# A change to a kernel

A Trainium2 kernel in Tile for eight cores. Each change is traced through the code before it is run; then its result is given, and at the end why.

## The inputs

From the reference program:

~~~python
kernel_name = 'mk_perceiver_d1_seqx_r2_eb7e4a'
~~~

The reference program's inputs, by name, type and shape, before any split over the cores:

~~~text
x: bfloat16 [8, 64, 512]
ctx_1024: bfloat16 [8, 1601, 512]
L0_xattn_Wq: bfloat16 [512, 512]
L0_xattn_bq: bfloat16 [512]
L0_xattn_Wkv: bfloat16 [512, 1024]
L0_xattn_bkv: bfloat16 [1024]
L0_xattn_Wproj: bfloat16 [512, 512]
L0_xattn_bproj: bfloat16 [512]
L0_attn_WQ: bfloat16 [16, 512, 64]
L0_attn_WK: bfloat16 [16, 512, 64]
L0_attn_WV_down: bfloat16 [16, 512, 64]
L0_attn_WV_up: bfloat16 [16, 64, 512]
L0_ffn_Wg: bfloat16 [512, 8]
L0_ffn_bg: bfloat16 [8]
L0_ffn_W1: bfloat16 [8, 512, 2048]
L0_ffn_b1: bfloat16 [8, 2048]
L0_ffn_W2: bfloat16 [8, 2048, 512]
L0_ffn_b2: bfloat16 [8, 512]
~~~

## The kernel

This version passes the check below.

~~~python
from concourse import mybir
import concourse.bass as bass
BF = mybir.dt.bfloat16
F32 = mybir.dt.float32
I32 = mybir.dt.int32
ALU = mybir.AluOpType
ACT = mybir.ActivationFunctionType
AX = mybir.AxisListType
GROUPS = [list(range(8))]
RANKS = ("core_a", "core_b", "hbm")
FMIN = -3.4028234663852886e38
LN_EXP_SET = 6
DEN_LO, DEN_HI = 1e-30, 1e35
def input_shard_spec():
    return {
        "x": (RANKS, None, None),
        "ctx_1024": (RANKS, None, None),
        "L0_ffn_W1": (RANKS, None, None),
        "L0_ffn_W2": (RANKS, None, None),
        "L0_ffn_b1": (RANKS, None),
        "L0_ffn_b2": (RANKS, None),
    }
def kernel(tc, ins, outs):
    nc = tc.nc
    V, S, G, T, SP = nc.vector, nc.scalar, nc.gpsimd, nc.tensor, nc.sync
    KG = [(1536, 1, 65), (0, 4, 128), (512, 4, 128), (1024, 4, 128)]
    with (
        tc.tile_pool(name="one", bufs=1) as one,
        tc.tile_pool(name="work", bufs=2) as work,
        tc.tile_pool(name="ps_a", bufs=2, space=bass.MemoryType.PSUM) as psa,
        tc.tile_pool(name="ps_b", bufs=2, space=bass.MemoryType.PSUM) as psb,
        tc.tile_pool(name="ps_c", bufs=2, space=bass.MemoryType.PSUM) as psc,
        tc.tile_pool(name="ps_d", bufs=1, space=bass.MemoryType.PSUM) as psd,
    ):
        def sb(name, shape, dt=BF):
            return one.tile(shape, dt, name=name)
        def wk_(name, shape, dt=BF):
            return work.tile(shape, dt, name=name, bufs=2 if name == "cT" else 1)
        def pa(shape, dt=F32):
            return psa.tile(shape, dt, name="pa")
        def pb(shape, dt=F32):
            return psb.tile(shape, dt, name="pb")
        def pc(shape, dt=F32):
            return psc.tile(shape, dt, name="pc")
        def row(ap):
            return ap.rearrange("(o c) -> o c", o=1)
        S.add_instruction(mybir.InstLoadActFuncSet(name=nc.get_next_instruction_name(), act_func_set_id=LN_EXP_SET, engine=mybir.EngineType.Activation, ins=[], outs=[]))
        ctx = ins["ctx_1024"][0]
        Wkv = ins["L0_xattn_Wkv"].rearrange("(k p) c -> p k c", p=128)
        ctx_sb = [sb(f"ctx{g}", [kw, nt, 512]) for g, (_, nt, kw) in enumerate(KG)]
        def load_ctx(g):
            r0, nt, kw = KG[g]
            SP.dma_start(out=ctx_sb[g][:], in_=ctx[r0:r0 + nt * kw, :].rearrange("(p t) d -> p t d", t=nt))
        wk = sb("wk", [128, 4, 512])
        wv = sb("wv", [128, 4, 512])
        wq = sb("wq", [128, 4, 512])
        bq = sb("bq", [1, 512])
        x_sb = sb("x_sb", [64, 512])
        bpj = sb("bpj", [64, 512])
        load_ctx(0)
        SP.dma_start(out=x_sb[:], in_=ins["x"][0])
        load_ctx(1)
        for h in range(2):
            SP.dma_start(out=wk[:, :, 256 * h:256 * h + 256], in_=Wkv[:, :, 256 * h:256 * h + 256])
        SP.dma_start(out=wq[:], in_=ins["L0_xattn_Wq"].rearrange("(k p) c -> p k c", p=128))
        SP.dma_start(out=bq[:], in_=row(ins["L0_xattn_bq"]))
        SP.dma_start(out=wv[:], in_=Wkv[:, :, 512:1024])
        load_ctx(2)
        load_ctx(3)
        wp = sb("wp", [128, 4, 512])
        SP.dma_start(out=wp[:], in_=ins["L0_xattn_Wproj"].rearrange("(k p) c -> p k c", p=128))
        SP.dma_start(out=bpj[:], in_=row(ins["L0_xattn_bproj"]).to_broadcast([64, 512]))
        bvT = sb("bvT", [128, 4])
        SP.dma_start(out=bvT[:], in_=ins["L0_xattn_bkv"][512:1024].rearrange("(k p) -> p k", p=128))
        def headw(name, key):
            t = one.tile([128, 4, 16, 64], BF, name=name, tag=name)
            for k in range(4):
                SP.dma_start(out=t[:, k], in_=ins[key].rearrange("n (k p) d -> k p n d", k=4)[k])
            return t
        wU = sb("wU", [128, 8, 512])
        SP.dma_start(out=wU[:], in_=ins["L0_attn_WV_up"].rearrange("(q h) d e -> (h d) q e", h=2))
        wK = headw("wK", "L0_attn_WK")
        wQ = headw("wQ", "L0_attn_WQ")
        wD = headw("wD", "L0_attn_WV_down")
        wg = sb("wg", [128, 4, 8])
        SP.dma_start(out=wg[:], in_=ins["L0_ffn_Wg"].rearrange("(k p) e -> p k e", k=4))
        bg = sb("bg", [64, 8])
        SP.dma_start(out=bg[:], in_=row(ins["L0_ffn_bg"]).to_broadcast([64, 8]))
        w1 = sb("w1", [128, 4, 2048])
        SP.dma_start(out=w1[:], in_=ins["L0_ffn_W1"][0].rearrange("(k p) h -> p k h", k=4))
        b1 = sb("b1", [128, 16])
        SP.dma_start(out=b1[:], in_=ins["L0_ffn_b1"][0].rearrange("(p k) -> p k", k=16))
        b2 = sb("b2", [1, 512])
        SP.dma_start(out=b2[:], in_=ins["L0_ffn_b2"][:, :])
        w2 = sb("w2", [128, 16, 512])
        SP.dma_start(out=w2[:], in_=ins["L0_ffn_W2"][0].rearrange("(p k) c -> p k c", k=16))
        ident = sb("ident", [128, 128])
        G.memset(ident[:], 0.0)
        G.affine_select(out=ident[:], in_=ident[:], compare_op=ALU.not_equal, fill=1.0, base=0, pattern=[[-1, 128]], channel_multiplier=1)
        qb = sb("qb", [128, 4, 256])
        V.memset(qb[:], 0.0)
        ones1 = sb("ones1", [1, 128])
        G.memset(ones1[:], 1.0)
        eps = sb("eps", [128, 1], F32)
        G.memset(eps[:], 1e-5)
        va = []
        for g, (_, nt, kw) in enumerate(KG):
            t = sb(f"va{g}", [kw, nt, 16, 33])
            G.memset(t[:, :, :, 32:33], 1.0)
            va.append(t)
        def ln_stats(src, n, tag):
            st = sb(tag + "_st", [n, 6], F32)
            V.bn_stats(out=st[:], in_=src)
            mv = sb(tag + "_mv", [n, 2], F32)
            V.bn_aggr(out=mv[:], in_=st[:])
            return mv
        def rsqrt(out, src, bias=0.0):
            n = src.shape[0]
            S.activation(out, src, ACT.Ln, bias=eps[0:n])
            S.activation(out, out, ACT.Exp, scale=-0.5, bias=bias)
        mv1 = ln_stats(x_sb[:], 64, "ln1")
        r1 = sb("r1", [64, 1], F32)
        rsqrt(r1[:], mv1[:, 1:2])
        xn1 = sb("xn1", [64, 512])
        V.tensor_scalar(out=xn1[:], in0=x_sb[:], scalar1=mv1[:, 0:1], scalar2=r1[:], op0=ALU.subtract, op1=ALU.mult)
        xn1T = sb("xn1T", [128, 4, 64])
        def q_proj():
            xps = pa([128, 4, 64], BF)
            for k in range(4):
                T.transpose(xps[:, k, :], xn1[:, k * 128:(k + 1) * 128], ident[0:64, 0:64])
            V.tensor_copy(xn1T[:], xps[:])
            qps = pb([128, 4, 64])
            for m in range(4):
                for k in range(4):
                    T.matmul(qps[:, m, :], wq[:, k, m * 128:(m + 1) * 128], xn1T[:, k, :], start=(m == 0 and k == 0), stop=False, skip_group_check=True)
                T.matmul(qps[:, m, :], bq[:, m * 128:(m + 1) * 128], ones1[:, 0:64], start=False, stop=True, skip_group_check=True)
            for j in range(4):
                V.tensor_copy(qb[32 * j:32 * j + 32, :, 64 * j:64 * j + 64], qps[32 * j:32 * j + 32])
        scale = 32 ** -0.5
        kT = [sb(f"kT{g}", [128, 4, nt * kw]) for g, (_, nt, kw) in enumerate(KG)]
        av = psd.tile([128, 2, 512], F32, name="av")
        def scores(g, t, negmax=None):
            _, nt, kw = KG[g]
            pt = work.tile([128, 8, 2, 64], BF, name="pt", bufs=3)
            for hf in range(2):
                ps = pc([128, 512])
                for i in range(2):
                    m = hf * 2 + i
                    T.matmul(ps[0:kw, i * 256:(i + 1) * 256], kT[g][:, m, t * kw:(t + 1) * kw], qb[:, m, :],
                             start=(i == 0), stop=True, skip_group_check=True)
                if negmax is not None:
                    sel, mT = negmax
                    for i in range(4):
                        T.matmul(ps[0:kw, i * 128:(i + 1) * 128], sel[:, hf * 4 + i, 0:kw], mT[:], start=False, stop=True, skip_group_check=True)
                S.activation(pt[0:kw, :, hf, :], ps[0:kw].rearrange("p (q n) -> p q n", n=64), ACT.Exp, scale=scale)
            return pt
        def attend(g, t, pt, first, last):
            kw = KG[g][2]
            for pr in range(8):
                b, q = pr // 4, pr % 4
                T.matmul(av[:, b, q * 66:q * 66 + 66], pt[0:kw, pr].rearrange("p h n -> p (h n)"), va[g][0:kw, t, pr::8, :],
                         start=(first and q == 0), stop=last, skip_group_check=True)
        pending = []
        for g, (_, nt, kw) in enumerate(KG):
            c = ctx_sb[g]
            cT = wk_("cT", [128, 4, 4, 128])
            for t in range(nt):
                ps = pa([128, 4, 128], BF)
                for k in range(4):
                    T.transpose(ps[:, k, 0:kw], c[:, t, k * 128:(k + 1) * 128], ident[0:kw, 0:kw])
                V.tensor_copy(cT[:, :, t, 0:kw], ps[:, :, 0:kw])
            n = nt * kw
            for m in range(4):
                ps = pb([128, 512])
                for k in range(4):
                    rhs = cT[:, k, :, :].rearrange("p t c -> p (t c)")[:, 0:n]
                    T.matmul(ps[:, 0:n], wk[:, k, m * 128:(m + 1) * 128], rhs, start=(k == 0), stop=(k == 3))
                (V.tensor_copy if m % 2 == 0 else S.copy)(kT[g][:, m, :], ps[:, 0:n])
            if g == 0:
                q_proj()
            for t in range(nt):
                ps = pb([128, 512])
                for k in range(4):
                    T.matmul(ps[0:kw, :], cT[:, k, t, 0:kw], wv[:, k, :], start=(k == 0), stop=(k == 3))
                V.tensor_copy(va[g][:, t, :, 0:32], ps[0:kw].rearrange("p (h d) -> p h d", d=32))
                pending.append((g, t, scores(g, t)))
                if len(pending) > 1:
                    pg, ptt, ppt = pending.pop(0)
                    attend(pg, ptt, ppt, pg == 0, False)
        pg, ptt, ppt = pending.pop(0)
        attend(pg, ptt, ppt, False, True)
        ln8 = sb("ln8", [128, 1], F32)
        G.memset(ln8[:], -2.0794415416798357)
        identf = sb("identf", [128, 128], F32)
        G.tensor_copy(identf[:], ident[:])
        mean1 = sb("mean1", [128, 128])
        G.memset(mean1[:], 1.0 / 512)
        blk = sb("blk", [128, 128])
        G.memset(blk[:], 0.0)
        G.memset(blk[0:64, 0:64], 1.0)
        G.memset(blk[64:128, 64:128], 1.0)
        blkf = sb("blkf", [128, 2], F32)
        G.tensor_copy(blkf[:], blk[:, 63:65])
        eye = sb("eye", [128, 64])
        maskT = sb("maskT", [128, 8, 64])
        G.memset(eye[:], 0.0)
        G.memset(maskT[:], 0.0)
        for h in range(2):
            hs = slice(64 * h, 64 * h + 64)
            G.affine_select(out=eye[hs], in_=eye[hs], compare_op=ALU.not_equal, fill=1.0, base=0, pattern=[[1, 64]], channel_multiplier=-1)
            G.affine_select(out=maskT[hs], in_=maskT[hs], compare_op=ALU.is_ge, fill=-1e30, base=0, pattern=[[0, 8], [-1, 64]], channel_multiplier=1)
        qk = sb("qk", [128, 8, 128])
        G.memset(qk[:], 0.0)
        iota8 = sb("iota8", [64, 8], F32)
        G.iota(iota8[:], pattern=[[1, 8]], base=0, channel_multiplier=0, allow_small_or_imprecise_dtypes=True)
        def centre(w, n, tag, by=1.0):
            rm = sb(tag + "_rm", [128, n], F32)
            rmb = sb(tag + "_rmb", [128, n])
            for k in range(n):
                jk = wk_("cjunk", [128, 512])
                S.activation(jk[:], w[:, k, :], ACT.Identity, accum_out=rm[:, k:k + 1])
            V.tensor_scalar(out=rm[:], in0=rm[:], scalar1=1.0 / 512, scalar2=None, op0=ALU.mult)
            V.tensor_scalar(out=rmb[:], in0=rm[:], scalar1=by, scalar2=None, op0=ALU.mult)
            for k in range(n):
                if by == 1.0:
                    G.tensor_scalar(out=w[:, k, :], in0=w[:, k, :], scalar1=rm[:, k:k + 1], scalar2=None, op0=ALU.subtract)
                else:
                    G.tensor_scalar(out=w[:, k, :], in0=w[:, k, :], scalar1=rm[:, k:k + 1], scalar2=by, op0=ALU.subtract, op1=ALU.mult)
            return w, rmb
        wpc, wpm = centre(wp, 4, "wp")
        wUc, wUm = centre(wU, 8, "wU", 1.0 / 16)
        xb = sb("xb", [64, 512], F32)
        G.tensor_tensor(out=xb[:], in0=x_sb[:], in1=bpj[:], op=ALU.add)
        mvb = ln_stats(xb[:], 64, "xb")
        V.tensor_scalar(out=xb[:], in0=xb[:], scalar1=mvb[:, 0:1], scalar2=None, op0=ALU.subtract)
        bw = pa([128, 8])
        for m in range(4):
            for k in range(4):
                T.matmul(bw[:, m:m + 1], wpc[:, k, m * 128:(m + 1) * 128], bvT[:, k:k + 1], start=(m == 0 and k == 0), stop=True, skip_group_check=True)
        bws = sb("bws", [128, 4], F32)
        V.tensor_copy(bws[:], bw[:, 0:4])
        xrp = pa([128, 4, 64])
        for m in range(4):
            T.transpose(xrp[:, m, :], xb[:, m * 128:(m + 1) * 128], identf[0:64, 0:64])
        xrT = sb("xrT", [128, 4, 64], F32)
        V.tensor_tensor(out=xrT[:], in0=xrp[:], in1=bws[:].unsqueeze(2).to_broadcast([128, 4, 64]), op=ALU.add)
        B4 = [128, 4, 64]
        B8 = [128, 8, 64]
        rec = sb("rec", [128, 8], F32)
        aoT = sb("aoT", [128, 2, 128])
        x1T = sb("x1T", B4, F32)
        x2T = sb("x2T", B4, F32)
        xn3T = sb("xn3T", B4)
        vd = sb("vd", B8)
        def bc(ap, n):
            return ap.unsqueeze(1).to_broadcast([ap.shape[0], n, ap.shape[1]])
        def cross_out():
            ao = wk_("ao", [128, 8, 32])
            avv = av[:, :, 0:264].rearrange("p b (q c) -> p b q c", q=4)
            for h in range(2):
                hs = slice(64 * h, 64 * h + 64)
                V.reciprocal(rec[hs].rearrange("p (b q) -> p b q", b=2), avv[hs, :, :, 33 * h + 32])
                V.tensor_tensor(out=ao[hs].rearrange("p (b q) d -> p b q d", b=2), in0=avv[hs, :, :, 33 * h:33 * h + 32],
                                in1=rec[hs].rearrange("p (b q) -> p b q", b=2).unsqueeze(3).to_broadcast([64, 2, 4, 32]), op=ALU.mult)
            aops = pa([128, 2, 128], BF)
            for b in range(2):
                T.transpose(aops[:, b, :], ao[:, 4 * b:4 * b + 4, :].rearrange("p q d -> p (q d)"), ident[:])
            V.tensor_copy(aoT[:, 0], aops[:, 0])
            S.copy(aoT[:, 1], aops[:, 1])
            prj = pb(B4)
            for i, (b, h) in enumerate([(0, 0), (0, 1), (1, 0), (1, 1)]):
                for m in range(4):
                    T.matmul(prj[:, m, :], wpc[:, 2 * h + b, m * 128:(m + 1) * 128], aoT[:, b, 64 * h:64 * h + 64],
                             start=(i == 0 and m == 0), stop=(i == 3), skip_group_check=True)
            x1b = wk_("x1b", B4)
            V.tensor_tensor(out=x1b[:], in0=prj[:], in1=xrT[:], op=ALU.add)
            V.tensor_tensor(out=x1T[:], in0=prj[:], in1=xrT[:], op=ALU.add)
            return x1b
        def rstd_cols(xbf, tag):
            sq = wk_(tag + "sq", B4)
            S.activation(sq[:], xbf, ACT.Square)
            vps = pa([128, 64])
            for k in range(4):
                T.matmul(vps[:], mean1[:], sq[:, k, :], start=(k == 0), stop=(k == 3))
            r = wk_(tag + "r", [128, 64], F32)
            rsqrt(r[:], vps[:])
            return r, sq
        def headproj(w, x1b, pool):
            ps = pool(B8)
            for pr in range(8):
                for k in range(4):
                    T.matmul(ps[:, pr, :], w[:, k, 2 * pr:2 * pr + 2, :].rearrange("p n d -> p (n d)"), x1b[:, k, :],
                             start=(pr == 0 and k == 0), stop=(k == 3), skip_group_check=True)
            return ps
        def finish(x1b, r2, dn):
            dl = pb(B4)
            for pr in range(8):
                for m in range(4):
                    T.matmul(dl[:, m, :], wUc[:, pr, m * 128:(m + 1) * 128], vd[:, pr, :], start=(pr == 0 and m == 0), stop=(pr == 7), skip_group_check=True)
            x2b = wk_("x2b", B4)
            V.tensor_tensor(out=x2b[:], in0=dl[:], in1=dn[:], op=ALU.add)
            V.tensor_tensor(out=x2T[:], in0=dl[:], in1=dn[:], op=ALU.add)
            r3, _ = rstd_cols(x2b[:], "c")
            V.tensor_tensor(out=xn3T[:], in0=x2T[:], in1=bc(r3[:], 4), op=ALU.mult)
        def resid(r2):
            rp = wk_("rp", [128, 64], F32)
            G.tensor_scalar(out=rp[:], in0=r2[:], scalar1=1.0, scalar2=None, op0=ALU.add)
            dn = wk_("dn", B4, F32)
            G.tensor_tensor(out=dn[:], in0=x1T[:], in1=bc(rp[:], 4), op=ALU.mult)
            return dn
        x1b = cross_out()
        sT = pc(B8)
        T.matmul(sT[:].rearrange("p a b -> p (a b)"), ident[:], maskT[:].rearrange("p a b -> p (a b)"), start=True, stop=True, skip_group_check=True)
        kps = headproj(wK, x1b, pb)
        r2, sq2 = rstd_cols(x1b[:], "b")
        vr = pa([128, 4])
        for h in range(2):
            for k in range(4):
                T.matmul(vr[64 * h:64 * h + 64, 0:1], sq2[:, k, :], mean1[:, 0:1], start=(k == 0), stop=(k == 3))
        rq = sb("rq", [128, 1], F32)
        rsqrt(rq[:], vr[:, 0:1], ln8[:])
        kS = sb("kS", B8)
        V.tensor_tensor(out=kS[:], in0=kps[:], in1=bc(r2[:], 8), op=ALU.mult)
        qps = headproj(wQ, x1b, pb)
        V.tensor_copy(qk[0:64, :, 0:64], qps[0:64])
        S.copy(qk[64:128, :, 64:128], qps[64:128])
        kq = sb("kq", B8, F32)
        V.tensor_tensor(out=kq[:], in0=qps[:], in1=kS[:], op=ALU.mult)
        dps = headproj(wD, x1b, pb)
        dT = sb("dT", B8)
        V.tensor_tensor(out=dT[:], in0=dps[:], in1=bc(r2[:], 8), op=ALU.mult)
        for pr in range(8):
            T.matmul(sT[:, pr, :], qk[:, pr, :], kS[:, pr, :], start=False, stop=True, skip_group_check=True)
        dg = pa([128, 4, 2])
        for i in range(4):
            T.matmul(dg[:, i, :], kq[:, 2 * i:2 * i + 2, :].rearrange("p a b -> p (a b)"), blkf[:], start=(i == 0), stop=True, skip_group_check=True)
        dge = sb("dge", [128, 8], F32)
        S.activation(dge[:], dg[:].rearrange("p a b -> p (a b)"), ACT.Exp, scale=rq[:])
        dn = resid(r2)
        ex = sb("ex", B8)
        S.activation(ex[:], sT[:], ACT.Exp, scale=rq[:])
        exf = ex[:].rearrange("p a b -> p (a b)")
        d2 = pa([128, 4, 2])
        for i in range(4):
            T.matmul(d2[:, i, :], exf[:, i * 128:(i + 1) * 128], blk[:, 63:65], start=(i == 0), stop=True, skip_group_check=True)
        rr = sb("rr", [128, 8], F32)
        V.reciprocal(rr[:], d2[:].rearrange("p a b -> p (a b)"))
        rrb = sb("rrb", [128, 8])
        V.tensor_tensor(out=rrb[:], in0=rr[:], in1=dge[:], op=ALU.mult)
        nps = pc(B8)
        for i in range(4):
            for h in range(2):
                T.matmul(nps[64 * h:64 * h + 64].rearrange("p a b -> p (a b)")[:, i * 128:(i + 1) * 128], rrb[:, 2 * i + h:2 * i + h + 1].to_broadcast([128, 64]), ident[:],
                         start=(i == 0), stop=True, skip_group_check=True)
        V.tensor_tensor(out=vd[:], in0=nps[:], in1=dT[:], op=ALU.mult)
        junk = sb("junk", B8)
        zc = sb("zc", [128, 1], F32)
        V.tensor_scalar(out=junk[:], in0=sT[:], scalar1=0.0, scalar2=0.0, op0=ALU.is_equal, op1=ALU.add, accum_out=zc[:])
        bad = sb("bad", [128, 3, 8], F32)
        V.tensor_scalar(out=bad[:, 0], in0=d2[:].rearrange("p a b -> p (a b)"), scalar1=DEN_LO, scalar2=None, op0=ALU.is_ge)
        V.scalar_tensor_tensor(out=bad[:, 0], in0=d2[:].rearrange("p a b -> p (a b)"), scalar=DEN_HI, in1=bad[:, 0], op0=ALU.is_le, op1=ALU.mult)
        V.tensor_scalar(out=bad[:, 1], in0=rec[:], scalar1=1.0 / DEN_HI, scalar2=None, op0=ALU.is_ge)
        V.scalar_tensor_tensor(out=bad[:, 1], in0=rec[:], scalar=1.0 / DEN_LO, in1=bad[:, 1], op0=ALU.is_le, op1=ALU.mult)
        V.tensor_scalar(out=bad[:, 2], in0=bad[:, 0], scalar1=zc[:], scalar2=None, op0=ALU.is_gt)
        V.tensor_tensor(out=bad[:, 1], in0=bad[:, 1], in1=bad[:, 2], op=ALU.min)
        okm = sb("okm", [128, 1], F32)
        V.tensor_reduce(out=okm[:], in_=bad[:, 1], axis=AX.X, op=ALU.min)
        okb = sb("okb", [128, 1])
        V.tensor_copy(okb[:], okm[:])
        fps = pa([1, 1])
        T.matmul(fps[:], okb[:], blk[:, 0:1], start=True, stop=False)
        T.matmul(fps[:], okb[:], blk[:, 64:65], start=False, stop=True)
        flag = sb("flag", [1, 1], I32)
        V.tensor_scalar(out=flag[:], in0=fps[:], scalar1=127.5, scalar2=None, op0=ALU.is_lt)
        finish(x1b, r2, dn)
        fv = nc.values_load(flag[0:1, 0:1], min_val=0, max_val=1)
        with tc.If(fv != 0):
            mx = wk_("mx", [128, 8], F32)
            mg = wk_("mg", [128, 8, 4], F32)
            for g, (_, nt, kw) in enumerate(KG):
                for p in range(8):
                    ps = pb([128, 512])
                    m, i = p // 2, p % 2
                    T.matmul(ps[:, 0:nt * kw], qb[:, m, i * 128:(i + 1) * 128], kT[g][:, m, :], start=True, stop=True)
                    V.tensor_reduce(out=mg[:, p, g:g + 1], in_=ps[:, 0:nt * kw], axis=AX.X, op=ALU.max)
            V.tensor_reduce(out=mx[:], in_=mg[:], axis=AX.X, op=ALU.max)
            mps = pa([8, 128])
            T.transpose(mps[:], mx[:], identf[:])
            mT = wk_("mT", [8, 128])
            V.tensor_scalar(out=mT[:], in0=mps[:], scalar1=-1.0, scalar2=None, op0=ALU.mult)
            sel = wk_("sel", [8, 8, 128])
            V.tensor_copy(sel[:], ident[0:8, 0:8].unsqueeze(2).to_broadcast([8, 8, 128]))
            tiles = [(g, t) for g, (_, nt, _) in enumerate(KG) for t in range(nt)]
            for i, (g, t) in enumerate(tiles):
                attend(g, t, scores(g, t, (sel, mT)), i == 0, i == len(tiles) - 1)
            x1c = cross_out()
            s2, _ = rstd_cols(x1c[:], "e")
            G.memset(qk[:], 0.0)
            kps = headproj(wK, x1c, pb)
            for h in range(2):
                hs = slice(64 * h, 64 * h + 64)
                V.tensor_tensor(out=qk[hs, :, 64 * h:64 * h + 64], in0=kps[hs], in1=bc(s2[hs], 8), op=ALU.mult)
            qps = headproj(wQ, x1c, pb)
            qT = wk_("qT", B8)
            V.tensor_tensor(out=qT[:], in0=qps[:], in1=bc(s2[:], 8), op=ALU.mult)
            sc = pc(B8)
            for pr in range(8):
                T.matmul(sc[:, pr, :], qk[:, pr, :], qT[:, pr, :], start=(pr == 0), stop=True, skip_group_check=True)
            dps = headproj(wD, x1c, pb)
            dTe = wk_("dTe", B8)
            V.tensor_tensor(out=dTe[:], in0=dps[:], in1=bc(s2[:], 8), op=ALU.mult)
            tri = wk_("tri", B8, F32)
            V.tensor_copy(tri[:], sc[:])
            for h in range(2):
                hs = slice(64 * h, 64 * h + 64)
                G.affine_select(out=tri[hs], in_=tri[hs], compare_op=ALU.is_ge, fill=0.0, base=0, pattern=[[0, 8], [1, 64]], channel_multiplier=-1)
            zz = wk_("zz", B8, F32)
            V.tensor_scalar(out=zz[:], in0=tri[:], scalar1=0.0, scalar2=FMIN, op0=ALU.is_equal, op1=ALU.mult)
            V.tensor_tensor(out=tri[:], in0=tri[:], in1=zz[:], op=ALU.add)
            mz = wk_("mz", [128, 8], F32)
            V.tensor_reduce(out=mz[:], in_=tri[:], axis=AX.X, op=ALU.max)
            V.tensor_tensor(out=tri[:], in0=tri[:], in1=mz[:].unsqueeze(2).to_broadcast(B8), op=ALU.subtract)
            S.activation(tri[:], tri[:], ACT.Exp, scale=0.125)
            V.tensor_reduce(out=mz[:], in_=tri[:], axis=AX.X, op=ALU.add)
            V.reciprocal(mz[:], mz[:])
            V.tensor_tensor(out=tri[:], in0=tri[:], in1=bc(eye[:], 8), op=ALU.mult)
            rr = wk_("rr", B8)
            V.tensor_tensor(out=rr[:], in0=tri[:], in1=mz[:].unsqueeze(2).to_broadcast(B8), op=ALU.mult)
            aps = pc(B8)
            T.matmul(aps[:].rearrange("p a b -> p (a b)"), blk[:], rr[:].rearrange("p a b -> p (a b)"), start=True, stop=True)
            V.tensor_tensor(out=vd[:], in0=aps[:], in1=dTe[:], op=ALU.mult)
            finish(x1c, s2, resid(s2))
        every = sb("every", [128, 8, 4, 64])
        with tc.collective(replica_groups=GROUPS, shared_outs=[every[:]], sems=1) as cc:
            inc = cc.remote_dma_broadcast_einops(every[:], xn3T[:], remote_sem=cc.sems[0], repeat="R p k t -> S p R k t")
            cc.wait_inc(cc.sems[0], inc, acquire=[every[:]])
        lps = pa([64, 8])
        for k in range(4):
            T.matmul(lps[:], xn3T[:, k, :], wg[:, k, :], start=(k == 0), stop=(k == 3))
        lg = sb("lg", [64, 8], F32)
        V.tensor_tensor(out=lg[:], in0=lps[:], in1=bg[:], op=ALU.add)
        m8 = sb("m8", [64, 8], F32)
        V.max(out=m8[:], in_=lg[:])
        i8 = sb("i8", [64, 8], mybir.dt.uint32)
        V.max_index(out=i8[:], in_max=m8[:], in_values=lg[:])
        if8 = sb("if8", [64, 8], F32)
        V.tensor_copy(if8[:], i8[:])
        V.tensor_scalar(out=lg[:], in0=lg[:], scalar1=m8[:, 0:1], scalar2=None, op0=ALU.subtract)
        ge = sb("ge", [64, 8], F32)
        zs = sb("zs", [64, 1], F32)
        S.activation(ge[:], lg[:], ACT.Exp, accum_out=zs[:])
        V.reciprocal(zs[:], zs[:])
        mk = sb("mk", [64, 8], F32)
        V.tensor_scalar(out=mk[:], in0=iota8[:], scalar1=if8[:, 0:1], scalar2=None, op0=ALU.is_equal)
        V.scalar_tensor_tensor(out=mk[:], in0=iota8[:], scalar=if8[:, 1:2], in1=mk[:], op0=ALU.is_equal, op1=ALU.add)
        gs = sb("gs", [64, 1], F32)
        V.tensor_scalar(out=ge[:], in0=ge[:], scalar1=zs[:], scalar2=None, op0=ALU.mult)
        V.tensor_tensor(out=ge[:], in0=ge[:], in1=mk[:], op=ALU.mult)
        V.tensor_reduce(out=gs[:], in_=ge[:], axis=AX.X, op=ALU.add)
        V.tensor_scalar(out=gs[:], in0=gs[:], scalar1=1e-12, scalar2=None, op0=ALU.max)
        V.reciprocal(gs[:], gs[:])
        gate = sb("gate", [64, 8, 1], F32)
        V.tensor_scalar(out=gate[:, :, 0], in0=ge[:], scalar1=gs[:], scalar2=None, op0=ALU.mult)
        gcol = sb("gcol", [128, 4, 1], F32)
        with tc.collective(replica_groups=GROUPS, shared_outs=[gcol[:]], sems=1) as cc:
            inc = cc.remote_dma_broadcast_einops(gcol[:], gate[:], remote_sem=cc.sems[0], rearrange="R (t p) S c -> S (R p) t c", sizes={"t": 4, "p": 16})
            cc.wait_inc(cc.sems[0], inc, acquire=[gcol[:]])
        mups = pa([64, 4])
        i = 0
        for b in range(2):
            for h in range(2):
                T.matmul(mups[:, 0:1], aoT[:, b, 64 * h:64 * h + 64], wpm[:, 2 * h + b:2 * h + b + 1], start=(i == 0), stop=False)
                i += 1
        for pr in range(8):
            T.matmul(mups[:, 0:1], vd[:, pr, :], wUm[:, pr:pr + 1], start=False, stop=(pr == 7))
        bvm = pa([64, 4])
        for k in range(4):
            T.matmul(bvm[:, 0:1], bvT[:, k:k + 1].to_broadcast([128, 64]), wpm[:, k:k + 1], start=(k == 0), stop=(k == 3))
        mu = sb("mu", [64, 1], F32)
        V.tensor_tensor(out=mu[:], in0=mups[:, 0:1], in1=mvb[:, 0:1], op=ALU.add)
        V.tensor_tensor(out=mu[:], in0=bvm[:, 0:1], in1=mu[:], op=ALU.add)
        xp = pa([64, 4, 128])
        for m in range(4):
            T.transpose(xp[:, m, :], x2T[:, m, :], identf[:])
        x2n = sb("x2n", [64, 512], F32)
        V.tensor_scalar(out=x2n[:], in0=xp[:].rearrange("p a b -> p (a b)"), scalar1=mu[:], scalar2=None, op0=ALU.add)
        hT = sb("hT", [128, 16, 4, 8, 16])
        for m in range(16):
            ps = pb([128, 512])
            for k in range(4):
                T.matmul(ps[:], w1[:, k, m::16], every[:, :, k, :], start=(k == 0), stop=(k == 3))
            S.activation(hT[:, m].rearrange("p t s q -> p s t q"), ps[:].rearrange("p (s t q) -> p s t q", s=8, t=4), ACT.Gelu, bias=b1[:, m:m + 1])
        yy = sb("yy", [128, 4, 512])
        z = sb("z", [64, 512])
        fo = sb("fo", [64, 512])
        fin = [one.tile([32, 8, 512], BF, name=f"fin{i}", tag=("wK", "wQ")[i]) for i in range(2)]
        for half in range(2):
            zs_ = slice(32 * half, 32 * half + 32)
            for t in (2 * half, 2 * half + 1):
                ps = pc([128, 512])
                for m in range(16):
                    T.matmul(ps[:], hT[:, m, t].rearrange("p s q -> p (s q)"), w2[:, m, :], start=(m == 0), stop=False)
                T.matmul(ps[:], ones1[:], b2[:], start=False, stop=True)
                V.tensor_scalar(out=yy[:, t, :], in0=ps[:], scalar1=gcol[:, t, :], scalar2=None, op0=ALU.mult)
            with tc.collective(replica_groups=GROUPS, shared_outs=[z[zs_]], shared_ins=[yy[:, 2 * half:2 * half + 2]], sems=1) as cc:
                src = yy[:, 2 * half:2 * half + 2]
                inc = cc.remote_dma_broadcast_einops(z[zs_], src, remote_sem=cc.sems[0], reduce="R (S p) t n -> S (t p) n", op=ALU.add)
                cc.wait_inc(cc.sems[0], inc, acquire=[z[zs_]], acquire_for_writing=[src])
            V.tensor_tensor(out=fo[zs_], in0=z[zs_], in1=x2n[zs_], op=ALU.add)
            with tc.collective(replica_groups=GROUPS, shared_outs=[fin[half][:]], sems=1) as cc:
                inc = cc.remote_dma_broadcast_einops(fin[half][:], fo[zs_], remote_sem=cc.sems[0], repeat="R p f -> S p R f")
                cc.wait_inc(cc.sems[0], inc, acquire=[fin[half][:]])
            SP.dma_start(out=outs[0][:, zs_, :].rearrange("b p f -> p b f"), in_=fin[half][:])
~~~

## The check

Each version is built for the chip and then run in the instruction-level simulator with its race detector on. The run must end, and the outputs must be finite and agree with the reference within bounds. A version can fail by a data race, a semaphore race, a deadlock, NaN or inf, wrong values, a read of memory that it has not written, or a refusal by the build. The simulator fills memory that was never written with NaN and refuses most reads of bytes that still belong to an earlier tile. Tile gives a tile its slot at its first write; tiles of one tag take their slots in the order in which the code first writes them, while other ready work may be reordered; a deadlock over slots is found when the kernel is built.

## Change 1, to the kernel above

~~~diff
--- before.py
+++ after.py
@@ -10,6 +10,7 @@
 RANKS = ("core_a", "core_b", "hbm")
 FMIN = -3.4028234663852886e38
 LN_EXP_SET = 6
+CAP = 256
 DEN_LO, DEN_HI = 1e-30, 1e35
 def input_shard_spec():
     return {
@@ -32,8 +33,8 @@
         tc.tile_pool(name="ps_c", bufs=2, space=bass.MemoryType.PSUM) as psc,
         tc.tile_pool(name="ps_d", bufs=1, space=bass.MemoryType.PSUM) as psd,
     ):
-        def sb(name, shape, dt=BF):
-            return one.tile(shape, dt, name=name)
+        def sb(name, shape, dt=BF, tag=None):
+            return one.tile(shape, dt, name=name, tag=tag or name)
         def wk_(name, shape, dt=BF):
             return work.tile(shape, dt, name=name, bufs=2 if name == "cT" else 1)
         def pa(shape, dt=F32):
@@ -211,8 +212,20 @@
             G.affine_select(out=maskT[hs], in_=maskT[hs], compare_op=ALU.is_ge, fill=-1e30, base=0, pattern=[[0, 8], [-1, 64]], channel_multiplier=1)
         qk = sb("qk", [128, 8, 128])
         G.memset(qk[:], 0.0)
-        iota8 = sb("iota8", [64, 8], F32)
+        iota8 = sb("iota8", [128, 8], F32)
         G.iota(iota8[:], pattern=[[1, 8]], base=0, channel_multiplier=0, allow_small_or_imprecise_dtypes=True)
+        iotaC = sb("iotaC", [128, CAP])
+        G.iota(iotaC[:], pattern=[[1, CAP]], base=1, channel_multiplier=0, allow_small_or_imprecise_dtypes=True)
+        upto = sb("upto", [128, 128])
+        G.memset(upto[:], 1.0)
+        G.affine_select(out=upto[:], in_=upto[:], compare_op=ALU.is_ge, fill=0.0, base=0, pattern=[[1, 128]], channel_multiplier=-1)
+        onesb = sb("onesb", [128, 128])
+        G.memset(onesb[:], 1.0)
+        yov = sb("yov", [128, 2, 4, 256])
+        G.memset(yov[:], 0.0)
+        pidf = sb("pidf", [128, 1], F32)
+        pid = nc.gpsimd.partition_id()
+        G.tensor_copy(pidf[:], iota8[:, bass.ds(pid, 1)])
         def centre(w, n, tag, by=1.0):
             rm = sb(tag + "_rm", [128, n], F32)
             rmb = sb(tag + "_rmb", [128, n])
@@ -250,7 +263,8 @@
         aoT = sb("aoT", [128, 2, 128])
         x1T = sb("x1T", B4, F32)
         x2T = sb("x2T", B4, F32)
-        xn3T = sb("xn3T", B4)
+        pay = sb("pay", [64, 264], F32)
+        x2c = sb("x2c", [64, 512], F32)
         vd = sb("vd", B8)
         def bc(ap, n):
             return ap.unsqueeze(1).to_broadcast([ap.shape[0], n, ap.shape[1]])
@@ -300,8 +314,22 @@
             x2b = wk_("x2b", B4)
             V.tensor_tensor(out=x2b[:], in0=dl[:], in1=dn[:], op=ALU.add)
             V.tensor_tensor(out=x2T[:], in0=dl[:], in1=dn[:], op=ALU.add)
-            r3, _ = rstd_cols(x2b[:], "c")
-            V.tensor_tensor(out=xn3T[:], in0=x2T[:], in1=bc(r3[:], 4), op=ALU.mult)
+            sq = wk_("csq", B4)
+            S.activation(sq[:], x2b[:], ACT.Square)
+            vr = pa([64, 4])
+            for k in range(4):
+                T.matmul(vr[:, 0:1], sq[:, k, :], mean1[:, 0:1], start=(k == 0), stop=(k == 3))
+            r3 = wk_("r3", [64, 1], F32)
+            rsqrt(r3[:], vr[:, 0:1])
+            xp = pb([64, 4, 128])
+            for m in range(4):
+                T.transpose(xp[:, m, :], x2T[:, m, :], identf[:])
+            V.tensor_scalar(out=pay[:, 0:256].bitcast(BF), in0=xp[:].rearrange("p a b -> p (a b)"), scalar1=r3[:], scalar2=None, op0=ALU.mult)
+            lps = pa([64, 8])
+            for k in range(4):
+                T.matmul(lps[:], x2b[:, k, :], wg[:, k, :], start=(k == 0), stop=(k == 3))
+            V.scalar_tensor_tensor(out=pay[:, 256:264], in0=lps[:], scalar=r3[:], in1=bg[:], op0=ALU.mult, op1=ALU.add)
+            S.copy(x2c[:], xp[:].rearrange("p a b -> p (a b)"))
         def resid(r2):
             rp = wk_("rp", [128, 64], F32)
             G.tensor_scalar(out=rp[:], in0=r2[:], scalar1=1.0, scalar2=None, op0=ALU.add)
@@ -430,41 +458,90 @@
             T.matmul(aps[:].rearrange("p a b -> p (a b)"), blk[:], rr[:].rearrange("p a b -> p (a b)"), start=True, stop=True)
             V.tensor_tensor(out=vd[:], in0=aps[:], in1=dTe[:], op=ALU.mult)
             finish(x1c, s2, resid(s2))
-        every = sb("every", [128, 8, 4, 64])
-        with tc.collective(replica_groups=GROUPS, shared_outs=[every[:]], sems=1) as cc:
-            inc = cc.remote_dma_broadcast_einops(every[:], xn3T[:], remote_sem=cc.sems[0], repeat="R p k t -> S p R k t")
-            cc.wait_inc(cc.sems[0], inc, acquire=[every[:]])
-        lps = pa([64, 8])
-        for k in range(4):
-            T.matmul(lps[:], xn3T[:, k, :], wg[:, k, :], start=(k == 0), stop=(k == 3))
-        lg = sb("lg", [64, 8], F32)
-        V.tensor_tensor(out=lg[:], in0=lps[:], in1=bg[:], op=ALU.add)
-        m8 = sb("m8", [64, 8], F32)
-        V.max(out=m8[:], in_=lg[:])
-        i8 = sb("i8", [64, 8], mybir.dt.uint32)
-        V.max_index(out=i8[:], in_max=m8[:], in_values=lg[:])
-        if8 = sb("if8", [64, 8], F32)
-        V.tensor_copy(if8[:], i8[:])
-        V.tensor_scalar(out=lg[:], in0=lg[:], scalar1=m8[:, 0:1], scalar2=None, op0=ALU.subtract)
-        ge = sb("ge", [64, 8], F32)
-        zs = sb("zs", [64, 1], F32)
-        S.activation(ge[:], lg[:], ACT.Exp, accum_out=zs[:])
-        V.reciprocal(zs[:], zs[:])
-        mk = sb("mk", [64, 8], F32)
-        V.tensor_scalar(out=mk[:], in0=iota8[:], scalar1=if8[:, 0:1], scalar2=None, op0=ALU.is_equal)
-        V.scalar_tensor_tensor(out=mk[:], in0=iota8[:], scalar=if8[:, 1:2], in1=mk[:], op0=ALU.is_equal, op1=ALU.add)
-        gs = sb("gs", [64, 1], F32)
-        V.tensor_scalar(out=ge[:], in0=ge[:], scalar1=zs[:], scalar2=None, op0=ALU.mult)
-        V.tensor_tensor(out=ge[:], in0=ge[:], in1=mk[:], op=ALU.mult)
-        V.tensor_reduce(out=gs[:], in_=ge[:], axis=AX.X, op=ALU.add)
-        V.tensor_scalar(out=gs[:], in0=gs[:], scalar1=1e-12, scalar2=None, op0=ALU.max)
-        V.reciprocal(gs[:], gs[:])
-        gate = sb("gate", [64, 8, 1], F32)
-        V.tensor_scalar(out=gate[:, :, 0], in0=ge[:], scalar1=gs[:], scalar2=None, op0=ALU.mult)
-        gcol = sb("gcol", [128, 4, 1], F32)
-        with tc.collective(replica_groups=GROUPS, shared_outs=[gcol[:]], sems=1) as cc:
-            inc = cc.remote_dma_broadcast_einops(gcol[:], gate[:], remote_sem=cc.sems[0], rearrange="R (t p) S c -> S (R p) t c", sizes={"t": 4, "p": 16})
-            cc.wait_inc(cc.sems[0], inc, acquire=[gcol[:]])
+        ev = sb("ev", [128, 4, 264], F32)
+        with tc.collective(replica_groups=GROUPS, shared_outs=[ev[:]], sems=1) as cc:
+            inc = cc.remote_dma_broadcast_einops(ev[:], pay[:], remote_sem=cc.sems[0], repeat="R (t p) f -> S (R p) t f", sizes={"t": 4, "p": 16})
+            cc.wait_inc(cc.sems[0], inc, acquire=[ev[:]])
+        lgv = ev[:, :, 256:264]
+        evb = ev[:, :, 0:256].bitcast(BF)
+        m8 = sb("m8", [128, 4, 8], F32)
+        i8 = sb("i8", [128, 4, 8], mybir.dt.uint32)
+        for t in range(4):
+            V.max(out=m8[:, t, :], in_=lgv[:, t, :])
+        for t in range(4):
+            V.max_index(out=i8[:, t, :], in_max=m8[:, t, :], in_values=lgv[:, t, :])
+        s1 = sb("s1", [128, 4], F32)
+        sel = sb("sel", [128, 4])
+        V.tensor_scalar(out=s1[:], in0=i8[:, :, 0], scalar1=pidf[:], scalar2=None, op0=ALU.is_equal)
+        V.scalar_tensor_tensor(out=sel[:], in0=i8[:, :, 1], scalar=pidf[:], in1=s1[:], op0=ALU.is_equal, op1=ALU.add)
+        pos = pa([128, 8])
+        T.matmul(pos[:, 0:4], upto[:], sel[:], start=True, stop=False, skip_group_check=True)
+        for t in range(1, 4):
+            T.matmul(pos[:, t:4], onesb[:], sel[:, 0:4 - t], start=False, stop=(t == 3), skip_group_check=True)
+        for t in range(4):
+            T.matmul(pos[:, 4:5], onesb[:], sel[:, t:t + 1], start=False, stop=(t == 3), skip_group_check=True)
+        p1 = sb("p1", [128, 4], F32)
+        V.tensor_tensor(out=p1[:], in0=pos[:, 0:4], in1=sel[:], op=ALU.mult)
+        def gather(P, p, xg):
+            xps = [pb([128, 2, CAP]) for _ in range(2)]
+            for t in range(4):
+                V.tensor_scalar(out=P[:, t, :], in0=iotaC[:], scalar1=p[:, t:t + 1], scalar2=None, op0=ALU.is_equal)
+                for k in range(4):
+                    T.matmul(xps[k // 2][:, k % 2, :], evb[:, t, k * 128:(k + 1) * 128], P[:, t, :],
+                             start=(t == 0 and k % 2 == 0), stop=(t == 3), skip_group_check=True)
+            V.tensor_copy(xg[:, 0:2, :], xps[0][:])
+            S.copy(xg[:, 2:4, :], xps[1][:])
+        def transposed(P, PT):
+            for c in range(2):
+                ps = pa([128, 4, 128], BF)
+                for t in range(4):
+                    T.transpose(ps[:, t, :], P[:, t, c * 128:(c + 1) * 128], ident[:])
+                (V.tensor_copy if c else S.copy)(PT[:, c, :, :], ps[:])
+        def ffn1(xg, h):
+            for m in range(16):
+                ps = pb([128, CAP])
+                for k in range(4):
+                    T.matmul(ps[:], w1[:, k, m::16], xg[:, k, :], start=(k == 0), stop=(k == 3))
+                S.activation(h[:, m, :], ps[:], ACT.Gelu, bias=b1[:, m:m + 1])
+        def ffn2(h, y, dh):
+            cols = slice(256 * dh, 256 * dh + 256)
+            for c in range(2):
+                ps = pc([128, 256])
+                for m in range(16):
+                    T.matmul(ps[:], h[:, m, c * 128:(c + 1) * 128], w2[:, m, cols], start=(m == 0), stop=False)
+                T.matmul(ps[:], ones1[:], b2[:, cols], start=False, stop=True)
+                V.tensor_copy(y[:, c, :], ps[:])
+        def scatter(PT, y, dh, add, out):
+            for t in range(4):
+                ps = pb([128, 256])
+                for c in range(2):
+                    T.matmul(ps[:], PT[:, c, t, :], y[:, c, :], start=(c == 0), stop=(c == 1))
+                V.scalar_tensor_tensor(out=out[:, dh, t, :], in0=ps[:], scalar=gate[:, t:t + 1], in1=add[:, dh, t, :], op0=ALU.mult, op1=ALU.add)
+        P = sb("P", [128, 4, CAP])
+        PT = sb("PT", [128, 2, 4, 128])
+        xg = sb("xg", [128, 4, CAP])
+        hT = sb("hT", [128, 16, CAP], tag="wU")
+        gather(P, p1, xg)
+        cnt = sb("cnt", [1, 1], I32)
+        V.tensor_copy(cnt[:], pos[0:1, 4:5])
+        dl9 = sb("dl9", [128, 4, 9], F32)
+        V.tensor_tensor(out=dl9[:, :, 0:8], in0=lgv, in1=m8[:, :, 0:1].to_broadcast([128, 4, 8]), op=ALU.subtract)
+        V.tensor_tensor(out=dl9[:, :, 8:9], in0=m8[:, :, 1:2], in1=m8[:, :, 0:1], op=ALU.subtract)
+        S.activation(dl9[:], dl9[:], ACT.Exp)
+        zz4 = sb("zz4", [128, 4], F32)
+        V.tensor_reduce(out=zz4[:], in_=dl9[:, :, 0:8], axis=AX.X, op=ALU.add)
+        e2 = dl9[:, :, 8]
+        gd = sb("gd", [128, 4], F32)
+        V.tensor_scalar(out=gd[:], in0=e2, scalar1=1.0, scalar2=None, op0=ALU.add)
+        V.scalar_tensor_tensor(out=gd[:], in0=zz4[:], scalar=1e-12, in1=gd[:], op0=ALU.mult, op1=ALU.max)
+        V.reciprocal(gd[:], gd[:])
+        gate = sb("gate", [128, 4], F32)
+        V.tensor_tensor(out=gate[:], in0=sel[:], in1=s1[:], op=ALU.subtract)
+        V.tensor_tensor(out=gate[:], in0=gate[:], in1=e2, op=ALU.mult)
+        V.tensor_tensor(out=gate[:], in0=gate[:], in1=s1[:], op=ALU.add)
+        V.tensor_tensor(out=gate[:], in0=gate[:], in1=gd[:], op=ALU.mult)
+        ffn1(xg, hT)
+        transposed(P, PT)
         mups = pa([64, 4])
         i = 0
         for b in range(2):
@@ -479,35 +556,36 @@
         mu = sb("mu", [64, 1], F32)
         V.tensor_tensor(out=mu[:], in0=mups[:, 0:1], in1=mvb[:, 0:1], op=ALU.add)
         V.tensor_tensor(out=mu[:], in0=bvm[:, 0:1], in1=mu[:], op=ALU.add)
-        xp = pa([64, 4, 128])
-        for m in range(4):
-            T.transpose(xp[:, m, :], x2T[:, m, :], identf[:])
         x2n = sb("x2n", [64, 512], F32)
-        V.tensor_scalar(out=x2n[:], in0=xp[:].rearrange("p a b -> p (a b)"), scalar1=mu[:], scalar2=None, op0=ALU.add)
-        hT = sb("hT", [128, 16, 4, 8, 16])
-        for m in range(16):
-            ps = pb([128, 512])
-            for k in range(4):
-                T.matmul(ps[:], w1[:, k, m::16], every[:, :, k, :], start=(k == 0), stop=(k == 3))
-            S.activation(hT[:, m].rearrange("p t s q -> p s t q"), ps[:].rearrange("p (s t q) -> p s t q", s=8, t=4), ACT.Gelu, bias=b1[:, m:m + 1])
-        yy = sb("yy", [128, 4, 512])
-        z = sb("z", [64, 512])
-        fo = sb("fo", [64, 512])
-        fin = [one.tile([32, 8, 512], BF, name=f"fin{i}", tag=("wK", "wQ")[i]) for i in range(2)]
-        for half in range(2):
-            zs_ = slice(32 * half, 32 * half + 32)
-            for t in (2 * half, 2 * half + 1):
-                ps = pc([128, 512])
-                for m in range(16):
-                    T.matmul(ps[:], hT[:, m, t].rearrange("p s q -> p (s q)"), w2[:, m, :], start=(m == 0), stop=False)
-                T.matmul(ps[:], ones1[:], b2[:], start=False, stop=True)
-                V.tensor_scalar(out=yy[:, t, :], in0=ps[:], scalar1=gcol[:, t, :], scalar2=None, op0=ALU.mult)
-            with tc.collective(replica_groups=GROUPS, shared_outs=[z[zs_]], shared_ins=[yy[:, 2 * half:2 * half + 2]], sems=1) as cc:
-                src = yy[:, 2 * half:2 * half + 2]
-                inc = cc.remote_dma_broadcast_einops(z[zs_], src, remote_sem=cc.sems[0], reduce="R (S p) t n -> S (t p) n", op=ALU.add)
-                cc.wait_inc(cc.sems[0], inc, acquire=[z[zs_]], acquire_for_writing=[src])
-            V.tensor_tensor(out=fo[zs_], in0=z[zs_], in1=x2n[zs_], op=ALU.add)
-            with tc.collective(replica_groups=GROUPS, shared_outs=[fin[half][:]], sems=1) as cc:
-                inc = cc.remote_dma_broadcast_einops(fin[half][:], fo[zs_], remote_sem=cc.sems[0], repeat="R p f -> S p R f")
-                cc.wait_inc(cc.sems[0], inc, acquire=[fin[half][:]])
-            SP.dma_start(out=outs[0][:, zs_, :].rearrange("b p f -> p b f"), in_=fin[half][:])
+        V.tensor_scalar(out=x2n[:], in0=x2c[:], scalar1=mu[:], scalar2=None, op0=ALU.add)
+        y = sb("y", [128, 2, 2, 256])
+        ncnt = nc.values_load(cnt[0:1, 0:1], min_val=0, max_val=512)
+        with tc.If(ncnt > CAP):
+            p2 = wk_("p2", [128, 4], F32)
+            V.tensor_scalar(out=p2[:], in0=p1[:], scalar1=float(-CAP), scalar2=None, op0=ALU.add)
+            P2 = sb("P2", [128, 4, CAP], tag="wq")
+            PT2 = sb("PT2", [128, 2, 4, 128], tag="wk")
+            xg2 = sb("xg2", [128, 4, CAP], tag="wv")
+            h2 = sb("h2", [128, 16, CAP], tag="wD")
+            y2 = wk_("y2", [128, 2, 256])
+            gather(P2, p2, xg2)
+            transposed(P2, PT2)
+            ffn1(xg2, h2)
+            for dh in range(2):
+                ffn2(h2, y2, dh)
+                scatter(PT2, y2, dh, yov, yov)
+        yy = sb("yy", [128, 2, 4, 256])
+        z = sb("z", [64, 2, 256])
+        fo = sb("fo", [64, 2, 256])
+        fin = [one.tile([64, 8, 256], BF, name=f"fin{i}", tag=("wK", "wQ")[i]) for i in range(2)]
+        for dh in range(2):
+            ffn2(hT, y[:, dh], dh)
+            scatter(PT, y[:, dh], dh, yov, yy)
+            with tc.collective(replica_groups=GROUPS, shared_outs=[z[:, dh]], shared_ins=[yy[:, dh]], sems=1) as cc:
+                inc = cc.remote_dma_broadcast_einops(z[:, dh], yy[:, dh], remote_sem=cc.sems[0], reduce="R (S p) t n -> S (t p) n", op=ALU.add)
+                cc.wait_inc(cc.sems[0], inc, acquire=[z[:, dh]], acquire_for_writing=[yy[:, dh]])
+            V.tensor_tensor(out=fo[:, dh], in0=z[:, dh], in1=x2n[:, 256 * dh:256 * dh + 256], op=ALU.add)
+            with tc.collective(replica_groups=GROUPS, shared_outs=[fin[dh][:]], sems=1) as cc:
+                inc = cc.remote_dma_broadcast_einops(fin[dh][:], fo[:, dh], remote_sem=cc.sems[0], repeat="R p f -> S p R f")
+                cc.wait_inc(cc.sems[0], inc, acquire=[fin[dh][:]])
+            SP.dma_start(out=outs[0][:, :, 256 * dh:256 * dh + 256].rearrange("b p f -> p b f"), in_=fin[dh][:])
~~~

### Trace

1. The diff, hunk by hunk.
 - `CAP = 256` is new.
 - `sb` gains a `tag`, defaulting to the name.
 - `iota8` grows to 128 partitions. `iotaC`, `upto`, `onesb`, `yov`, `pidf` and a `partition_id()` register are new.
 - `xn3T` goes; `pay` [64,264] F32 and `x2c` [64,512] F32 come.
 - `finish` uses `pa` for `vr` and `lps` and `pb` for `xp`. It writes normalised rows and logits into `pay`, and `x2c`.
 - One collective `pay` -> `ev` replaces the `every` and `gcol` collectives. Each core computes routing for all 512 tokens.
 - `gather`, `transposed`, `ffn1`, `ffn2` and `scatter` are new, with `P`, `PT`, `xg`, `y`; `hT` takes tag `wU`.
 - An `If(ncnt > CAP)` uses tags `wq`, `wk`, `wv`, `wD`.
 - The final loop splits by columns (`dh`) instead of token halves.

2. `iotaC` is bf16 with `base=1`, so it holds 1..256. Is 256 exact in bf16? It is a power of two, and every smaller integer fits in 8 significant bits. `upto` keeps 1.0 where j - p >= 0. As lhsT, its product with `sel` at row j sums p <= j, an inclusive count.

3. `pidf` copies `iota8[:, bass.ds(pid, 1)]`, on G from an SBUF tile that G wrote first. The value is pid in every row. The weight shard and the old gate's `S` both follow the core's place in `GROUPS`, which is 0..7 in order. Whether `partition_id()` numbers cores the same way lies in unprinted lines.

4. `finish`: `vr[:, 0:1]` is `sq` (128 x 64) against `mean1[:, 0:1]`, four terms, giving a [64,1] mean square. `rsqrt` takes n = 64 and `eps[0:64]`, giving `r3` per token. `x2T[:, m, :]` is [128,64], so each transpose fills [64,128] of `xp`, 2048 bytes, one bank. V then writes `pay[:, 0:256].bitcast(BF)`, 512 bf16 values in 1024 bytes, and the logits take columns 256..263. Are all bytes of `pay` written? 256 + 8 = 264 columns over 64 rows, so yes.
 Logits are `(x2b @ wg) * r3 + bg`; the old form rounded after the scale instead of before. The relative rounding is of the same size, and a row scale commutes with the matmul. V and S both read `xp`; Tile serialises same-bank accesses by two engines within a tensor. `scalar_tensor_tensor` has one PSUM tensor, `lps`, and SBUF `bg`, within the limit of one PSUM input that the Trainium skill's PSUM page gives.

5. The first collective: `"R (t p) f -> S (R p) t f"` with t=4, p=16. Core R's token 16t + p lands at partition 16R + p, slot t; 8 x 16 = 128 partitions, 4 slots, 264 columns. That fills `ev` exactly. The old `gate` exchange split its source `(t p)` the same way; the builder's expansion is unprinted. `pay` is not rewritten after the send, because the only other `finish` is inside the earlier `If`. The `gcol` wait goes together with its DMA, and no reader of `gcol`, `every` or `xn3T` remains.

6. Selection: `max` and `max_index` run per t on 8 columns. `s1` compares uint32 `i8[:, :, 0]` with fp32 `pidf`. Is an integer input legal there? The Trainium skill's VectorE page says integer operands are converted to fp32, exact below 2^24, and indices are 0..7. `sel` is 0 or 1, exact in bf16.

7. `pos` counts, one bank. The first matmul writes columns 0..3 with `start=True`, clearing the bank's bits. At t=1, columns 1..3 receive totals of 0..2; at t=2, columns 2..3 receive totals 0..1; at t=3, column 3 receives total 0. Column 3 thus holds its own prefix plus totals 2, 1, 0. Column 4 has no start: does its first matmul add to stale data? Its bit was cleared by the first matmul, so it overwrites, then accumulates three more totals. Columns 5..7 are never read.

8. `gather`: `p1` is 0 for unselected tokens and 1..count otherwise, so `P` has a one only at slot p1 - 1. Two `pb` tiles of 2048 bytes use both `pb` slots. At t=0, k=0 starts bank 0, and k=1 writes columns 256..511 with the bit clear, overwriting. k=2 starts the other bank and k=3 overwrites there. At t=1 all four accumulate; at t=3 they stop. No second start occurs in either bank, so no partial sum is lost. Output is 128 features by 256 slots; unused slots are zero, not NaN. Could the two live tiles block each other? Earlier `pb` tiles end with copies that need no later `pb` tile, so both slots free.

9. Operand check: `evb` has row step 528 bf16 elements and unit inner step; its start is fp32 aligned. K=128 tokens, M=128, N=256 fit. `ffn1` reads `w1[:, k, m::16]` as before and writes all 16 x 256 columns of `hT`. Empty slots become finite Gelu of `b1`.

10. `hT` takes 16 x 256 x 2 = 8192 bytes in tag `wU`, also 8192. Does any `wU` read follow? `wUc` is read in `finish`, last inside the first `If`; `mups` reads `wUm`, a separate tile. `P2` 2048 bytes in `wq`, `PT2` 2048 in `wk`, `xg2` 2048 in `wv`, `h2` 8192 in `wD`: last old readers are `q_proj`, the key matmuls, the value matmuls, and `headproj(wD, ...)`, all earlier. `fin` tiles are 4096 bytes inside the 8192 of `wK` and `wQ`, whose last readers are also `headproj`. No cycle over slots.

11. Space: removed are `every` 4096, `hT` 16384, `xn3T` 512 and `cr` 256, while `yy`, `z`, `fo` keep their sizes. Added are `yov` 4096, `ev` 4224, `pay` 1056, `x2c` 2048, `P`, `PT`, `xg`, `y` 2048 each, constants 1024, `y2` 1024, and a few hundred bytes of small tiles. Growth is near 1 KiB. A rough total of all printed tiles comes to about 206000 bytes against about 212992 usable; it closes with several KiB to spare.

12. Gates: `dl9` columns 0..7 hold differences and column 8 holds second minus first, then Exp, so every element is written. The old gate is g/max(g1+g2, 1e-12) with g1 = 1/Z and g2 = e2/Z. The new one divides by max(1 + e2, 1e-12 Z), the same value. `sel - s1` marks second choice, times e2, plus `s1`: correct for 1, 2 and neither.

13. `scatter`: `PT[:, c, t, :]` is slot by token, so `y` returns to token rows, and zero columns give 0. `PT` is filled for c=0,1 and t=0..3 by two `pa` banks of transposes. `b2` reaches only selected tokens, weighted by the gate as before. `yov` is zeroed on G before any read, so the skipped branch reads zeros.

14. Overflow: with count 300, `p2 = p1 - 256` is 1..44 for the last tokens and non-positive for others; the maximum 512 gives 256, still in range. The branch holds no collective, so cores may take it differently. `scatter(..., yov, yov)` updates in place at equal addresses, with no partial overlap. `y2` is rewritten for dh=1 after the dh=0 matmuls, which Tile tracks.

15. Final loop: dh=0 sends `yy[:, 0]` by `"R (S p) t n -> S (t p) n"`, giving 4 x 16 = 64 rows in `z[:, 0]`; dh=1 uses disjoint columns. Row 16t + p matches the packing in step 5. `x2n` is `x2c + mu` in the same rows. `fin` [64,8,256] covers all 64 rows, and two column halves cover 512.

16. Nothing found fails. The riskiest new access is the dynamic read `iota8[:, bass.ds(pid, 1)]`, which closes on the 8 columns and `GROUPS` order if core numbering is the natural one. Next is the reshaping repeat into `ev`, closed by `sizes={"t": 4, "p": 16}` filling all 128 partitions. The residual doubt is an unprinted builder rule or a routing near-tie. The forecast is that the version passes.

Verdict before the run: it passes the check (chance of passing: 79 in 100).

### Result

The version passed the check.

## Why change 1 passed

A near version produced NaN or inf:

~~~text
concourse.bass_interp.WorkerFailure: Worker process crashed during simulation: 4 (exit code 1), 8 (exit code 1)
Worker 4 raised bass_rust.NonfiniteError: pay_835 has 2 nan elements, 0.005918560606060606%
(The other workers' errors are in this exception's `raised`, and on stderr.)
~~~

From that version to this one:

~~~diff
--- before.py
+++ after.py
@@ -264,5 +264,5 @@
         x1T = sb("x1T", B4, F32)
         x2T = sb("x2T", B4, F32)
-        pay = sb("pay", [64, 528])
+        pay = sb("pay", [64, 264], F32)
         x2c = sb("x2c", [64, 512], F32)
         vd = sb("vd", B8)
@@ -325,9 +325,9 @@
             for m in range(4):
                 T.transpose(xp[:, m, :], x2T[:, m, :], identf[:])
-            V.tensor_scalar(out=pay[:, 0:512], in0=xp[:].rearrange("p a b -> p (a b)"), scalar1=r3[:], scalar2=None, op0=ALU.mult)
+            V.tensor_scalar(out=pay[:, 0:256].bitcast(BF), in0=xp[:].rearrange("p a b -> p (a b)"), scalar1=r3[:], scalar2=None, op0=ALU.mult)
             lps = pa([64, 8])
             for k in range(4):
                 T.matmul(lps[:], x2b[:, k, :], wg[:, k, :], start=(k == 0), stop=(k == 3))
-            V.scalar_tensor_tensor(out=pay[:, 512:528].bitcast(F32), in0=lps[:], scalar=r3[:], in1=bg[:], op0=ALU.mult, op1=ALU.add)
+            V.scalar_tensor_tensor(out=pay[:, 256:264], in0=lps[:], scalar=r3[:], in1=bg[:], op0=ALU.mult, op1=ALU.add)
             S.copy(x2c[:], xp[:].rearrange("p a b -> p (a b)"))
         def resid(r2):
@@ -459,9 +459,10 @@
             V.tensor_tensor(out=vd[:], in0=aps[:], in1=dTe[:], op=ALU.mult)
             finish(x1c, s2, resid(s2))
-        ev = sb("ev", [128, 4, 528])
+        ev = sb("ev", [128, 4, 264], F32)
         with tc.collective(replica_groups=GROUPS, shared_outs=[ev[:]], sems=1) as cc:
             inc = cc.remote_dma_broadcast_einops(ev[:], pay[:], remote_sem=cc.sems[0], repeat="R (t p) f -> S (R p) t f", sizes={"t": 4, "p": 16})
             cc.wait_inc(cc.sems[0], inc, acquire=[ev[:]])
-        lgv = ev[:, :, 512:528].bitcast(F32)
+        lgv = ev[:, :, 256:264]
+        evb = ev[:, :, 0:256].bitcast(BF)
         m8 = sb("m8", [128, 4, 8], F32)
         i8 = sb("i8", [128, 4, 8], mybir.dt.uint32)
@@ -487,5 +488,5 @@
                 V.tensor_scalar(out=P[:, t, :], in0=iotaC[:], scalar1=p[:, t:t + 1], scalar2=None, op0=ALU.is_equal)
                 for k in range(4):
-                    T.matmul(xps[k // 2][:, k % 2, :], ev[:, t, k * 128:(k + 1) * 128], P[:, t, :],
+                    T.matmul(xps[k // 2][:, k % 2, :], evb[:, t, k * 128:(k + 1) * 128], P[:, t, :],
                              start=(t == 0 and k % 2 == 0), stop=(t == 3), skip_group_check=True)
             V.tensor_copy(xg[:, 0:2, :], xps[0][:])
~~~

The place where a near version broke is the mixed tile `pay`: bf16 rows and fp32 logits share one buffer with one declared dtype. The near version declared it bf16, `sb("pay", [64, 528])`, and wrote logits through `pay[:, 512:528].bitcast(F32)`.

Its message says `pay_835 has 2 nan elements, 0.005918560606060606%`. 2 of 64 x 528 = 33792 elements is exactly that percentage, so the check counted bf16 elements. The 512 fp32 logits give 512 low halves that are arbitrary bits; a half with exponent bits all ones and a fraction that is not zero reads as a bf16 NaN. About 2 in 512 is what chance gives. The message names no columns, but the passing version computes the same bytes: a NaN in the row columns would have been refused where the matmuls of `gather` read them as bf16, and that version passed.

The passing version declares `sb("pay", [64, 264], F32)` and `ev` as F32, with the bf16 rows as the bitcast side. A pair of bf16 values read as fp32 takes its exponent from one finite bf16, so it cannot be NaN or inf. The logits are read as what they are.

The rule is that where the check tests an operand, it does so in the dtype of the view through which it is read; the send reads `pay[:]` with no bitcast, so in its declared dtype. Only the view of the bytes differs, so the near version's failure is the checker's; no chip run is printed.

The trace in hindsight. No single step decided it; steps 4 to 8 closed the data path. Step 4 asked only "Are all bytes of `pay` written?" and passed over the dtype in which those bytes are checked, the risk the near version met.

Step 15: "dh=0 sends `yy[:, 0]`" is false. A broadcast with `reduce=` is a pull: each receiver reads its slice from all 8 cores' `yy`, and `remote_sem` counts 64 for all 8 cores' reads of this core's source.

Steps 3 and 5 rested on left-out lines, the numbering of `partition_id()` and the builder's expansion of `(t p)`. The pass settles both for these inputs in the simulator. The overflow branch of step 14 is not shown to have been run.

To carry over. When a change packs bf16 and fp32 data into one tile by `bitcast`, check what every byte means in the dtype of each view through which it is read, which for a send of the whole tile with no bitcast is the declared dtype: fp32 bits seen as bf16 can be NaN, while finite bf16 pairs seen as fp32 cannot.
